# A change to a kernel

A Trainium2 kernel in raw Bass. Each change is traced through the code before it is run; then its result is given, and at the end why.

## The inputs

From the reference program:

~~~python
kernel_name = 'mk_seq_preln_d1_jaxref_r8_c0f7f3'
~~~

The reference program's inputs, by name, type and shape:

~~~text
L0_attn_x: float32 [4, 512, 128]
L0_attn_W_rvk: float32 [384, 128]
L0_attn_W_out: float32 [128, 128]
L0_attn_time_decay: float32 [128]
L0_attn_time_first: float32 [128]
L0_ffn_Wqkv: float32 [6, 128, 3072]
L0_ffn_q_scale: float32 [6, 64]
L0_ffn_k_scale: float32 [6, 64]
L0_ffn_Wo: float32 [6, 1024, 128]
L0_ffn_ln_g: float32 [6, 128]
L0_ffn_ln_b: float32 [6, 128]
L0_ffn_W1: float32 [6, 128, 682]
L0_ffn_b1: float32 [6, 682]
L0_ffn_W2: float32 [6, 341, 128]
L0_ffn_b2: float32 [6, 128]
~~~

## The kernel

This version passes the check below. Parts that the changes do not touch are left out, as marked.

~~~python
from contextlib import ExitStack
import numpy as np
import concourse.bass as bass
from concourse import mybir
F32 = mybir.dt.float32
F32R = mybir.dt.float32r
BF16 = mybir.dt.bfloat16
I32 = mybir.dt.int32
ALU = mybir.AluOpType
ACT = mybir.ActivationFunctionType
AX = mybir.AxisListType
P = 128
BATCH, SEQ = 4, 512
DEPTH, HEADS, DH, WINDOW = 6, 16, 64, 32
INNER = HEADS * DH
NBLK = SEQ // P
NWIN = P // WINDOW
ITEMS = DEPTH * BATCH
BLOCKS = ITEMS * NBLK
CHUNK = 512
HPC = CHUNK // DH
QK_CHUNKS = 2 * INNER // CHUNK
W_CHUNKS = 3 * INNER // CHUNK
CHUNKS = W_CHUNKS
PAIRS = HEADS // 2
DIM_INNER = int(P * 4 * 2 / 3)
HID = [P, P, DIM_INNER - 2 * P]
NHID = len(HID)
QK_SCALE = 8.0
EPS = 1e-5
NEG_BIG = -1e38
MASKED = -1e30
# ... lines 33 to 39 left out
    base = (half + np.float32(0.4 * DH)) / np.float32(1.4 * DH)
# ... lines 41 to 60 left out
def need(eng, sem, value):
    if isinstance(value, int) and value <= 0:
        return
    eng.wait_ge(sem, value)
ROOT_STEPS = 10
def root_step(eng, n, x, y, tmp):
    if n == 0:
        return eng.tensor_scalar(y.bitcast(I32), x.bitcast(I32), -0.5, float(0x5F3759DF), ALU.mult, ALU.add)
    if n % 3 == 1:
        return eng.tensor_tensor(tmp, x, y, ALU.mult)
    if n % 3 == 2:
        return eng.scalar_tensor_tensor(tmp, tmp, -0.5, y, ALU.mult, ALU.mult)
    return eng.scalar_tensor_tensor(y, tmp, 1.5, y, ALU.add, ALU.mult)
def rsqrt(eng, seq, x, y, tmp, signal):
    for n in range(ROOT_STEPS - 1):
        seq(root_step(eng, n, x, y, tmp))
    root_step(eng, ROOT_STEPS - 1, x, y, tmp).then_inc(signal, 1)
class Chain:
    def __init__(self, eng, sem, base=0):
        self.eng, self.sem, self.count, self.base = eng, sem, 0, base
    def __call__(self, instruction):
        instruction.then_inc(self.sem, 1)
        self.count += 1
        self.eng.wait_ge(self.sem, self.base + self.count)
WEIGHT_ORDER = [4, 0, 1, 5, 2, 3]
def weight_columns(n):
    return slice(WEIGHT_ORDER[n] * CHUNK, (WEIGHT_ORDER[n] + 1) * CHUNK)
class SplitWeights:
    def __init__(self, sb, sem):
        self.raw = sb("w_raw", [P, 2, CHUNK])
        self.hi, self.lo = sb("w_hi", [P, 3 * INNER], F32R), sb("w_lo", [P, 3 * INNER], F32R)
        self.tables = sb("tables", [P, 2, 4, NBLK, DH])
        self.raw_loaded = [sem("raw_loaded0"), sem("raw_loaded1")]
        self.hi_ready, self.raw_used, self.tables_ready = sem("w_hi_ready"), sem("raw_used"), sem("tables_ready")
    def load(self, sp, w_qkv, layer, c):
        need(sp, self.raw_used, W_CHUNKS * layer + c - 1)
        sp.dma_start(self.raw[:, c % 2, :],
                     w_qkv[layer, :, weight_columns(c)]).then_inc(self.raw_loaded[c % 2], 16)
    def arrived(self, pool, layer, c):
        pool.wait_ge(self.raw_loaded[c % 2], 16 * (W_CHUNKS // 2) * layer + 16 * (c // 2 + 1))
    def split(self, pool, layer, c):
        cols = weight_columns(c)
        pool.tensor_scalar(self.hi[:, cols], self.raw[:, c % 2, :], 1.0, 0.0, ALU.mult, ALU.add).then_inc(self.hi_ready, 1)
        pool.wait_ge(self.hi_ready, W_CHUNKS * layer + c + 1)
        pool.tensor_tensor(self.lo[:, cols], self.raw[:, c % 2, :], self.hi[:, cols].bitcast(F32),
                           ALU.subtract).then_inc(self.raw_used, 1)
    def make_tables(self, pool, layer, qk_rows, rot):
        for kind in range(4):
            dst, row = self.tables[:, layer % 2, kind, :, :], qk_rows[:, layer, kind, :]
            pool.tensor_tensor(dst, rot[:, kind, :, :],
                               row.unsqueeze(1).to_broadcast([P, NBLK, DH]), ALU.mult).then_inc(self.tables_ready, 1)
def build(nc, x, w_rvk, w_out, time_decay, time_first, w_qkv, q_scale, k_scale, w_o, ln_g, ln_b,
          w_1, b_1, w_2, b_2, ident_in, center_in, rot_in, mask_in, out):
    x_res_dram = nc.dram_tensor("x_res_scratch", (P, BATCH, SEQ), F32, kind="Internal").ap()
    with ExitStack() as whole:
        def sb(name, shape, dt=F32, ctx=whole):
            return ctx.enter_context(nc.sbuf_tensor(name, shape, dt))
        def sem(name, ctx=whole):
            return ctx.enter_context(nc.semaphore(name))
        bank = [whole.enter_context(nc.psum_tensor(f"bank{i}", [P, 512], F32)) for i in range(8)]
# ... lines 121 to 137 left out
def time_mixing(nc, weights, w_qkv, bank, x, w_rvk, w_out, time_decay, time_first, q_scale, k_scale,
                ln_g, ln_b, b_1, b_2, ident_in, center_in, rot_in, mask_in, ident, center,
                mean_col, x_state, vecs, qk_rows, rot, mask_bf, ident_bf, x_res_dram):
    N_TABLE_LOADS = 2 + 2 * 3
    N_VEC = DEPTH * (2 * NHID + 3)
    VECTOR_ROUND = BATCH + 1
    with ExitStack() as ctx:
        def sb(name, shape, dt=F32):
            return ctx.enter_context(nc.sbuf_tensor("mix_" + name, shape, dt))
        def sem(name):
            return ctx.enter_context(nc.semaphore(name))
# ... lines 149 to 161 left out
        var, rstd, nt = (sb(name, [P, BATCH * NBLK]) for name in ("var", "rstd", "nt"))
# ... lines 163 to 184 left out
        def rounds():
            for t in range(BATCH + 2):
                yield tuple(b if 0 <= b < BATCH else None for b in (t, t - 1, t - 2))
# ... lines 188 to 248 left out
        def _(dve):
# ... lines 250 to 269 left out
            for at, (new, mid, old) in enumerate(rounds()):
# ... lines 271 to 281 left out
                if mid is not None:
# ... lines 283 to 285 left out
                    dve.tensor_tensor_scan(pp[:, p, 1:], w_neg[:].to_broadcast([P, SEQ]), k_s[:, p],
                                           NEG_BIG, ALU.add, ALU.max).then_inc(pp_ready, 1)
                    dve.wait_ge(pp_ready, b + 1)
                    prev = pp[:, p, 0:SEQ]
# ... lines 290 to 292 left out
                    dve.scalar_tensor_tensor(pk[:, p], k_s[:, p], first[:], prev, ALU.add,
                                             ALU.max).then_inc(pk_ready, 1)
                    dve.wait_ge(pk_ready, b + 1)
                    need(dve, f_ready, 2 * (b - 1))
# ... lines 297 to 304 left out
                if mid is not None:
# ... lines 306 to 309 left out
                    dve.tensor_tensor_scan(bb[:, p, 1:], e1[:, p], e2[:, p], 0.0, ALU.mult,
                                           ALU.add).then_inc(b_ready, 1)
                    seq(dve.tensor_tensor_scan(aa[:, p, 1:], e1[:, p], e2v[:, p], 0.0, ALU.mult, ALU.add))
                    dve.wait_ge(f_ready, 2 * b + 2)
                    seq(dve.tensor_tensor(f1a[:, p], f1[:, p], aa[:, p, 0:SEQ], ALU.mult))
                    dve.wait_ge(f2v_ready, b + 1)
                    dve.tensor_tensor(num[:, p], f1a[:, p], f2v[:, p], ALU.add).then_inc(dve_seq, 1)
                    seq.count += 1
                    dve.wait_ge(f1b_ready, b + 1)
# ... lines 319 to 321 left out
                    need(dve, o_ready, b - 1)
                    dve.tensor_tensor(rwkv[:, p], num[:, p], rden[:, p], ALU.mult).then_inc(rwkv_ready, 1)
                if old is not None:
                    b, p = old, old % 2
                    dve.wait_ge(bc_ready, b + 1)
                    dve.wait_ge(cen_evac, 2 * b + 2)
                    dve.tensor_tensor(x_state[:, b, :], bank[5][:], xc[:, p], ALU.mult).then_inc(xl_ready, 1)
                if at == 1:
                    dve.wait_ge(loaded_t, 16 * N_TABLE_LOADS)
# ... lines 331 to 376 left out
        def _(pe):
# ... lines 378 to 383 left out
            for at, (new, mid, old) in enumerate(rounds()):
# ... lines 385 to 402 left out
                if new is not None:
                    b, p = new, new % 2
                    need(pe, xt_evac, 2 * b)
                    pe.wait_ge(xn_ready, 4 * b + 4)
                    for j in range(NBLK):
                        mm = pe.transpose(bank[0][:, j * P:(j + 1) * P], xn[:, b * NBLK + j, :], ident[:])
# ... lines 409 to 424 left out
def transformer(nc, bank, weights, w_qkv, w_o, w_1, w_2, ident, center, mean_col, x_state, vecs, qk_rows,
                rot, mask_bf, ident_bf, vec_at):
    B1_UP, B1_GATE, B2, LN_G, LN_B = vec_at
    SLOTS, SLOT_OF, V_SLOTS = 8, [1, 2, 4, 5], {0: 0, 3: 1}
    PAD = WINDOW
    NVEC = 2 * NHID + 3
    VAR_AT = 512 - NBLK
    N_CONST = 5
    with ExitStack() as ctx:
        def sb(name, shape, dt=F32):
            return ctx.enter_context(nc.sbuf_tensor(name, shape, dt))
        def sem(name):
            return ctx.enter_context(nc.semaphore(name))
        xs = sb("xs", [P, SEQ])
        xs_hi, xs_lo = sb("xs_hi", [P, SEQ], F32R), sb("xs_lo", [P, SEQ], F32R)
        w_hi, w_lo, tables = weights.hi, weights.lo, weights.tables
        qk = sb("qk", [P, 2, QK_CHUNKS, CHUNK])
        qk_sin = sb("qk_sin", [P, QK_CHUNKS, CHUNK])
        squares = sb("squares", [P, 2, CHUNK])
        norm2 = sb("norm2", [P, QK_CHUNKS * HPC])
        norm_t = sb("norm_t", [P, QK_CHUNKS * HPC])
        rnorm = sb("rnorm", [P, QK_CHUNKS * HPC])
        q_t = sb("q_t", [P, PAIRS, P])
        k_t = sb("k_t", [P, PAIRS, PAD + SEQ])
        v = sb("v", [P, NBLK, 2, HEADS, DH + 1])
        probs = sb("probs", [P, 2, 2, 512])
        row_max = sb("row_max", [P, 2, HPC])
        p_t = sb("p_t", [P, 2, 4, P])
        row_sum = sb("row_sum", [P, 2, 2, 4])
        o = sb("o", [P, 2, 2, 4, DH])
        o_t = sb("o_t", [P, PAIRS, SEQ])
        w_o_s, w_1_s, w_2_s = sb("w_o_s", [P, PAIRS, P]), sb("w_1_s", [P, 2 * DIM_INNER]), sb("w_2_s", [P, NHID, P])
        vec = sb("vec", [P, NVEC])
        x1, xs2 = sb("x1", [P, SEQ]), sb("xs2", [P, SEQ])
        xc, xsq, xn = sb("xc", [P, SEQ]), sb("xsq", [P, SEQ]), sb("xn", [P, SEQ])
        var, rstd = sb("var", [P, NBLK]), sb("rstd", [P, NBLK])
        var_t = sb("var_t", [P, NBLK])
        gated, hidden = sb("gated", [P, SEQ]), sb("hidden", [P, NHID, SEQ])
        tail_w_loaded = sem("tail_w_loaded")
        chunk_ready, qk_turned, scores_ready = sem("chunk_ready"), sem("qk_turned"), sem("scores_ready")
        p_turned, o_ready, o_turned = sem("p_turned"), sem("o_ready"), sem("o_turned")
        wo_ready, cen_ready, var_ready, rstd_wide = (sem(s) for s in ("wo_ready", "cen_ready", "var_ready", "rstd_wide"))
        gate_ready, up_ready, y_ready = sem("gate_ready"), sem("up_ready"), sem("y_ready")
        v_moved = [sem("v_moved0"), sem("v_moved1")]
        xs_copied = sem("xs_copied")
        chunk_free, qk_evac, exp_ready = sem("chunk_free"), sem("qk_evac"), sem("exp_ready")
        p_evac, o_t_evac = sem("p_evac"), sem("o_t_evac")
        cen_evac, gelu_ready = sem("cen_evac"), sem("gelu_ready")
        xs_ready, rotated, summed, rnorm_ready = (sem(s) for s in ("xs_ready", "rotated", "summed", "rnorm_ready"))
        shifted_ready, o_normed, x1_done, xs2_ready = (sem(s) for s in ("scores_shifted", "o_normed", "x1_done", "xs2_ready"))
        rstd_ready, xn_ready, hidden_ready, x2_done = (sem(s) for s in ("rstd_ready", "xn_ready", "hidden_ready", "x2_done"))
        dve_seq, constants_ready = sem("dve_seq"), sem("constants_ready")
        qk_added, qk_normed = sem("qk_added"), sem("qk_normed")
        raw_used, tables_ready = weights.raw_used, weights.tables_ready
        def batch_slot(item):
            return x_state[:, item % BATCH, :]
        def moved_count(item, t):
            return 48 * item + (16 if t == 0 else 48) if t % 2 == 0 else 64 * item + 32 * (t // 2 + 1)
        def layer_of(item):
            return item // BATCH
        def steps(item, head, tail, back):
            for t in range(NBLK):
                if t - back >= 0:
                    yield (item, t - back, NBLK * item + t - back) if head else None
                else:
                    yield (item - 1, t - back + NBLK, NBLK * item + t - back) if tail else None
        def run(eng, body):
            for item in range(ITEMS + 1):
                body(item, item < ITEMS, item > 0)
        block = ctx.enter_context(nc.Block())
        @block.sync
        def _(sp):
            for layer in range(DEPTH):
                if layer > 0:
                    for c in range(W_CHUNKS):
                        weights.load(sp, w_qkv, layer, c)
                need(sp, x2_done, BATCH * layer)
                sp.dma_start(w_o_s[:], w_o[layer].rearrange("(p r) n -> r p n", r=P)).then_inc(tail_w_loaded, 16)
                sp.dma_start(w_1_s[:], w_1[layer]).then_inc(tail_w_loaded, 16)
                sp.dma_start(w_2_s[:, 0:2, :], w_2[layer, 0:2 * P].rearrange("(j r) n -> r j n", r=P)).then_inc(tail_w_loaded, 16)
                sp.dma_start(w_2_s[0:HID[2], 2, :], w_2[layer, 2 * P:]).then_inc(tail_w_loaded, 16)
        @block.gpsimd
        def _(pool):
            def split_tokens(item, part):
                cols = slice(part * SEQ // 2, (part + 1) * SEQ // 2)
                pool.wait_ge(xs_copied, 3 * (2 * item + part + 1))
                pool.tensor_tensor(xs_lo[:, cols], xs[:, cols],
                                   xs_hi[:, cols].bitcast(F32), ALU.subtract).then_inc(xs_ready, 1)
            split_tokens(0, 0)
            def body(item, head, tail):
                layer = (item + 1) // BATCH
                before_layer = (item + 1) % BATCH == 0 and layer < DEPTH
                for now in steps(item, head, tail, 0):
                    if now is None:
                        continue
                    _, t, g = now
                    par, prepare = t % 2, t == NBLK - 1 and before_layer
                    if t == NBLK - 2 and before_layer:
                        weights.make_tables(pool, layer, qk_rows, rot)
                    for c in range(QK_CHUNKS):
                        if prepare:
                            weights.arrived(pool, layer, c)
                        pool.wait_ge(rotated, QK_CHUNKS * g + c + 1)
                        pool.tensor_tensor(qk[:, par, c, :], qk[:, par, c, :], qk_sin[:, c, :],
                                           ALU.add).then_inc(qk_added, 1)
                        if t == 0 and c == 3:
                            split_tokens(item, 1)
                        if t == NBLK - 1 and c == 1 and item + 1 < ITEMS:
                            split_tokens(item + 1, 0)
                        if prepare:
                            weights.split(pool, layer, c)
                    for c in range(QK_CHUNKS):
                        if prepare and c == 1:
                            weights.arrived(pool, layer, 4)
                        if prepare and c == 2:
                            weights.arrived(pool, layer, 5)
                        if c == 0:
                            pool.wait_ge(rnorm_ready, g + 1)
                        pool.wait_ge(qk_added, QK_CHUNKS * g + c + 1)
                        view = qk[:, par, c, :].rearrange("p (h d) -> p h d", d=DH)
                        pool.tensor_tensor(view, view, rnorm[:, c * HPC:(c + 1) * HPC].unsqueeze(2)
                                           .to_broadcast([P, HPC, DH]), ALU.mult).then_inc(qk_normed, 1)
                        if prepare and c in (1, 2):
                            weights.split(pool, layer, 3 + c)
            run(pool, body)
        @block.vector
        def _(dve):
            seq = Chain(dve, dve_seq)
            half = P // 2
            for z in (xs[:, 0:1], k_t[:, :, 0:PAD], xs2[:, 0:1], v[0:PAD, 0, 0, :, :]):
                dve.memset(z, 0.0).then_inc(constants_ready, 1)
            dve.memset(v[:, :, 1, :, DH:DH + 1], 1.0).then_inc(constants_ready, 1)
            dve.wait_ge(constants_ready, N_CONST)
            roots = {}
            def start_roots(now, tail_item):
                if tail_item is not None:
                    dve.wait_ge(var_ready, tail_item + 1)
                    dve.tensor_scalar(var[:], bank[6][:, VAR_AT:VAR_AT + NBLK], EPS, None, ALU.add).then_inc(dve_seq, 1)
                    seq.count += 1
                if now:
                    _, t, g = now
                    dve.wait_ge(summed, QK_CHUNKS * (g + 1))
                    dve.tensor_scalar(norm2[:], norm2[:], 1e-24, None, ALU.max).then_inc(dve_seq, 1)
                    seq.count += 1
                roots["at"] = seq.base + seq.count
            def advance_roots(now, steps, tail_item):
                tiles = []
                if now:
                    _, t, g = now
                    tiles.append((norm2[:], rnorm[:], norm_t[:], rnorm_ready))
                if tail_item is not None:
                    tiles.append((var[:], rstd[:], var_t[:], rstd_ready))
                for n in steps if tiles else ():
                    dve.wait_ge(dve_seq, roots["at"])
                    if n == 0 and now:
                        need(dve, qk_normed, QK_CHUNKS * g)
                    for x, y, tmp, signal in tiles:
                        last = n == ROOT_STEPS - 1
                        root_step(dve, n, x, y, tmp).then_inc(signal if last else dve_seq, 1)
                        seq.count += 0 if last else 1
                    roots["at"] = seq.base + seq.count
            def rotate(now, item, c):
                _, t, g = now
                def table(k):
                    return tables[:, layer_of(item) % 2, k, t, :]
                kind = 2 * (c // 2)
                dve.wait_ge(chunk_ready, CHUNKS * g + SLOT_OF[c] + 1)
                need(dve, qk_turned, QK_CHUNKS * (g - 2) + c + 1)
                dve.tensor_tensor(qk[:, t % 2, c, :].rearrange("p (h d) -> p h d", d=DH),
                                  bank[SLOT_OF[c] % 2][:].rearrange("p (h d) -> p h d", d=DH),
                                  table(kind).unsqueeze(1).to_broadcast([P, HPC, DH]),
                                  ALU.mult).then_inc(dve_seq, 1)
                seq.count += 1
                need(dve, qk_added, QK_CHUNKS * (g - 1) + c + 1)
                dve.tensor_tensor(
                    qk_sin[:, c, :].rearrange("p (h a d) -> p h a d", a=2, d=DH // 2),
                    bank[SLOT_OF[c] % 2][:].rearrange("p (h a d) -> p h a d", a=2, d=DH // 2)[:, :, ::-1, :],
                    table(kind + 1).rearrange("p (a d) -> p a d", a=2).unsqueeze(1)
                    .to_broadcast([P, HPC, 2, DH // 2]), ALU.mult).then_inc(rotated, 1)
            def sum_squares(now, c):
                _, t, g = now
                dve.wait_ge(chunk_free, CHUNKS * g + SLOT_OF[c] + 1)
                dve.tensor_reduce(norm2[:, c * HPC:(c + 1) * HPC],
                                  squares[:, c % 2, :].rearrange("p (h d) -> p h d", d=DH),
                                  AX.X, ALU.add).then_inc(summed, 1)
            def sums_of(w):
                return bank[6 + w][:, 0:4 * (DH + 1)].rearrange("p (s d) -> p s d", d=DH + 1)
            def invert_sums(now, m, w):
                _, t, g = now
                dve.wait_ge(o_ready, 4 * g + 2 * m + w + 1)
                dve.reciprocal(row_sum[:, m, w, :].unsqueeze(2), sums_of(w)[:, :, DH:DH + 1]).then_inc(dve_seq, 1)
                seq.count += 1
                return seq.base + seq.count
            def normalise(now, m, w, inverted):
                _, t, g = now
                dve.wait_ge(dve_seq, inverted)
                need(dve, o_turned, 2 * (g - 1) + m + 1)
                dve.tensor_tensor(o[:, m, w, :, :], sums_of(w)[:, :, 0:DH],
                                  row_sum[:, m, w, :].unsqueeze(2).to_broadcast([P, 4, DH]),
                                  ALU.mult).then_inc(o_normed, 1)
            def shift_scores(now, r, halfway):
                _, t, g = now
                view = bank[4 + r][:].rearrange("p (s k) -> p s k", k=2 * WINDOW)
                dve.wait_ge(scores_ready, 2 * g + r + 1)
                dve.tensor_reduce(row_max[:, r, :], view, AX.X, ALU.max).then_inc(dve_seq, 1)
                seq.count += 1
                maximum_at = seq.base + seq.count
                halfway()
                dve.wait_ge(dve_seq, maximum_at)
                need(dve, p_turned, 2 * (g - 2) + r + 1)
                dve.tensor_tensor(probs[:, t % 2, r, :].rearrange("p (s k) -> p s k", k=2 * WINDOW),
                                  view, row_max[:, r, :].unsqueeze(2).to_broadcast([P, HPC, 2 * WINDOW]),
                                  ALU.subtract).then_inc(shifted_ready, 1)
            def body(item, head, tail):
                m = item - 1
                for step, (a, b, c) in enumerate(zip(*(steps(item, head, tail, back) for back in range(3)))):
                    ffn = tail and step == NBLK - 1
                    for slot in range(SLOTS):
                        if ffn and 3 <= slot < 3 + NHID:
# ... lines 644 to 647 left out
                            dve.scalar_tensor_tensor(hidden[0:n, j, :], bank[4][0:n, :], vec[0:n, B1_UP + j:B1_UP + j + 1],
                                                     gated[0:n, :], ALU.add, ALU.mult).then_inc(hidden_ready, 1)
                        if tail and step == 2 and slot == 3:
                            seq(dve.tensor_copy(vec[:], vecs[:, :, layer_of(m)]))
                            dve.wait_ge(wo_ready, item)
                            dve.tensor_tensor(x1[:], bank[4][:], batch_slot(m), ALU.add).then_inc(x1_done, 1)
                            dve.wait_ge(x1_done, item)
                            dve.tensor_copy(xs2[half:P, 1:SEQ], x1[half:P, 0:SEQ - 1]).then_inc(xs2_ready, 1)
# ... lines 656 to 670 left out
                        if ffn and slot == 6:
                            dve.wait_ge(y_ready, item)
                            dve.scalar_tensor_tensor(batch_slot(m), bank[5][:], vec[:, B2:B2 + 1], x1[:],
                                                     ALU.add, ALU.add).then_inc(x2_done, 1)
                            dve.wait_ge(x2_done, item)
                        if a and slot == 6:
                            sum_squares(a, 3)
                        if c and 3 <= slot < 7:
                            normalise(c, *place, inverted)
                        if a and slot == 3:
                            sum_squares(a, 1)
                        if a and slot == 5:
                            rotate(a, item, 3)
                        if slot == 6:
                            start_roots(a, root_tail)
                            if b:
                                shift_scores(b, 0, lambda: advance_roots(a, [0], root_tail))
                            else:
                                advance_roots(a, [0], root_tail)
                            advance_roots(a, [1, 2, 3, 4], root_tail)
                        if slot == 7:
                            if b:
                                shift_scores(b, 1, lambda: advance_roots(a, [5], root_tail))
                            else:
                                advance_roots(a, [5], root_tail)
                            advance_roots(a, range(6, ROOT_STEPS), root_tail)
                        if ffn and slot == 1:
                            dve.wait_ge(rstd_wide, item)
                            dve.wait_ge(cen_evac, 2 * item)
                            seq(dve.scalar_tensor_tensor(xn[:], xc[:], vec[:, LN_G:LN_G + 1], bank[4][:],
                                                         ALU.mult, ALU.mult))
                            dve.tensor_scalar(xn[:], xn[:], vec[:, LN_B:LN_B + 1], None, ALU.add).then_inc(xn_ready, 1)
            run(dve, body)
        @block.scalar
        def _(act):
            half = P // 2
            def shift_tokens(item, part):
                xb = batch_slot(item)
                lo, hi = part * SEQ // 2, (part + 1) * SEQ // 2
                before, lo1 = 3 * (2 * item + part), max(lo, 1)
                need(act, xs_ready, 2 * item + part)
                act.copy(xs[0:half, lo:hi], xb[0:half, lo:hi]).then_inc(xs_copied, 1)
                act.copy(xs[half:P, lo1:hi], xb[half:P, lo1 - 1:hi - 1]).then_inc(xs_copied, 1)
                act.wait_ge(xs_copied, before + 2)
                act.copy(xs_hi[:, lo:hi], xs[:, lo:hi]).then_inc(xs_copied, 1)
            act.wait_ge(constants_ready, N_CONST)
            shift_tokens(0, 0)
            def square(now, n):
                _, t, g = now
                act.wait_ge(rotated, QK_CHUNKS * g + n + 1)
                need(act, summed, QK_CHUNKS * g + n - 1)
                act.activation(squares[:, n % 2, :], bank[SLOT_OF[n] % 2][:], ACT.Square).then_inc(chunk_free, 1)
            def take_v(now, slot):
                item, t, g = now
                heads = slice(V_SLOTS[slot] * HPC, (V_SLOTS[slot] + 1) * HPC)
                act.wait_ge(chunk_ready, CHUNKS * g + slot + 1)
                if slot == 0 and item > 0:
                    act.wait_ge(o_ready, 4 * (g - NBLK) + 4)
                    for tt in (t, min(t + 1, NBLK - 1)):
                        act.wait_ge(v_moved[tt % 2], moved_count(item - 1, tt))
                act.copy(v[:, t, 1, heads, 0:DH],
                         bank[slot % 2][:].rearrange("p (h d) -> p h d", d=DH)).then_inc(chunk_free, 1)
            def move_v(now):
                item, t, g = now
                if t >= 2:
                    act.wait_ge(v_moved[t % 2], moved_count(item, t - 2))
                elif item > 0:
                    act.wait_ge(v_moved[t % 2], moved_count(item - 1, t + 2))
                act.wait_ge(chunk_free, CHUNKS * g + 4)
                act.dma_start(v[PAD:P, t, 0, :, :], v[0:P - PAD, t, 1, :, :]).then_inc(v_moved[t % 2], 16)
                if t > 0:
                    act.dma_start(v[0:PAD, t, 0, :, :], v[P - PAD:P, t - 1, 1, :, :]).then_inc(v_moved[t % 2], 16)
            def take_qk(now, n):
                _, t, g = now
                act.wait_ge(qk_turned, QK_CHUNKS * g + n + 1)
                need(act, scores_ready, 2 * g)
                pairs = slice(4 * (n % 2), 4 * (n % 2) + 4)
                dst = q_t[:, pairs, :] if n < 2 else k_t[:, pairs, PAD + P * t:PAD + P * (t + 1)]
                act.copy(dst, bank[2 + n % 2][:].rearrange("p (h d) -> p h d", d=P)).then_inc(qk_evac, 1)
            def exponentiate(now, r):
                _, t, g = now
                act.wait_ge(shifted_ready, 2 * g + r + 1)
                act.activation(probs[:, t % 2, r, :], probs[:, t % 2, r, :], ACT.Exp,
                               scale=QK_SCALE).then_inc(exp_ready, 1)
            def take_probs(now, r):
                _, t, g = now
                act.wait_ge(p_turned, 2 * g + r + 1)
                need(act, o_ready, 4 * g)
                act.copy(p_t[:, r, :, :], bank[2 + r][:].rearrange("p (s q) -> p s q", q=P)).then_inc(p_evac, 1)
            def take_o(now, n, item):
                _, t, g = now
                act.wait_ge(o_turned, 2 * g + n + 1)
                if t == 0 and n == 0:
                    need(act, wo_ready, item)
                dst = o_t[:, :, P * t:P * (t + 1)].rearrange("p a (w m q) -> p w m a q", w=2, q=WINDOW)
                act.copy(dst[:, :, n, :, :],
                         bank[2 + n][:].rearrange("p (w a q) -> p w a q", w=2, q=WINDOW)).then_inc(o_t_evac, 1)
            def body(item, head, tail):
                m = item - 1
                for step, (a, b, c) in enumerate(zip(*(steps(item, head, tail, back) for back in range(3)))):
                    for slot in range(SLOTS):
                        if a and slot == 1 and step == NBLK - 1:
                            act.wait_ge(chunk_ready, CHUNKS * (NBLK * item + NBLK - 1))
                            if item + 1 < ITEMS:
                                shift_tokens(item + 1, 0)
                        if a and slot == 4 and step == 0:
                            shift_tokens(item, 1)
                        if tail and step == NBLK - 1 and 3 <= slot < 3 + NHID:
                            j = slot - 3
                            n = HID[j]
                            act.wait_ge(gate_ready, NHID * m + j + 1)
                            if j > 0:
                                act.wait_ge(hidden_ready, NHID * m + j)
                            act.activation(gated[0:n, :], bank[5][0:n, :], ACT.Gelu,
                                           bias=vec[0:n, B1_GATE + j:B1_GATE + j + 1]).then_inc(gelu_ready, 1)
                        if a and slot == 0:
                            take_v(a, 0)
                        if c and slot == 0:
                            take_probs(c, 0)
                        if a and slot - 1 in SLOT_OF:
                            square(a, SLOT_OF.index(slot - 1))
                        if c and slot == 1:
                            take_probs(c, 1)
                        if tail and step == 2 and slot == 4:
                            act.wait_ge(x1_done, item)
                            act.copy(xs2[0:half, :], x1[0:half, :]).then_inc(xs2_ready, 1)
                        if tail and step == 2 and slot == 5:
                            act.wait_ge(cen_ready, item)
                            act.activation(xsq[:], bank[5][:], ACT.Square).then_inc(cen_evac, 1)
                            act.copy(xc[:], bank[5][:]).then_inc(cen_evac, 1)
                        if b and 2 <= slot < 6:
                            take_qk(b, slot - 2)
                        if b and slot == 7:
                            exponentiate(b, 0)
                        if a and slot == 3:
                            take_v(a, slot)
                        if a and slot == 6:
                            move_v(a)
                        if c and slot >= 6:
                            take_o(c, slot - 6, item)
                        if b and slot == 7:
                            exponentiate(b, 1)
            run(act, body)
        @block.tensor
        def _(pe):
# ... lines 816 to 830 left out
            def turn_qk(now, c, weighed):
                _, t, g = now
                pe.wait_ge(qk_normed, QK_CHUNKS * g + c + 1)
                if c < 2:
                    need(pe, p_evac, 2 * (g - 1) + c + 1)
                else:
                    pe.wait_ge(qk_evac, QK_CHUNKS * g + c - 1)
                for j in range(4):
                    if j == 3 and weighed:
# ... lines 840 to 843 left out
            def turn_probs(now, r):
                _, t, g = now
                pe.wait_ge(exp_ready, 2 * g + r + 1)
                need(pe, o_t_evac, 2 * g - 1 + r)
                for j in range(4):
                    mm = pe.transpose(bank[2 + r][:, j * P:(j + 1) * P],
                                      probs[:, t % 2, r, j * P:(j + 1) * P], ident[:])
                mm.then_inc(p_turned, 1)
            def turn_o(now, m, beside_b):
                _, t, g = now
                pe.wait_ge(o_normed, 4 * g + 2 * m + 2)
                if beside_b:
                    pe.wait_ge(qk_evac, QK_CHUNKS * (g + 1) + m + 3)
                for w in range(2):
                    for s in range(2):
                        mm = pe.transpose(bank[2 + m][:, (2 * w + s) * P:(2 * w + s + 1) * P],
                                          o[:, m, w, 2 * s:2 * s + 2, :].rearrange("p r d -> p (r d)"), ident[:])
                mm.then_inc(o_turned, 1)
            def score(now, r):
                _, t, g = now
                pe.wait_ge(qk_evac, QK_CHUNKS * (g + 1))
                need(pe, shifted_ready, 2 * g + r - 1)
                s_bank = bank[4 + r]
# ... lines 867 to 879 left out
            def before_weigh(now, m, w):
                _, t, g = now
                pe.wait_ge(p_evac, 2 * (g + 1))
                need(pe, o_normed, 4 * g + 2 * m + w - 1)
                if m == w == 0:
                    pe.wait_ge(v_moved[t % 2], moved_count(g // NBLK, t))
            def weigh(now, m, w):
                _, t, g = now
                row = slice(2 * WINDOW * w, 2 * WINDOW * (w + 1))
                for s in range(2):
                    for r in range(2):
                        for h in range(4):
                            quad = 2 * s + r
                            mm = pe.matmul(bank[6 + w][WINDOW * h:WINDOW * (h + 1), quad * (DH + 1):(quad + 1) * (DH + 1)],
                                           p_t[row, r, 2 * s + m, WINDOW * h:WINDOW * (h + 1)],
                                           v[row, t, m, 8 * s + 2 * h + r, :], start=True, stop=True)
                mm.then_inc(o_ready, 1)
            def tail_product(item, step, slot, scored):
# ... lines 898 to 907 left out
                        mm.then_inc(wo_ready, 1)
                if step == 2 and slot == 4:
                    pe.wait_ge(xs2_ready, 2 * item)
                    pe.wait_ge(shifted_ready, scored)
                    pe.matmul(bank[5][:], center[:], xs2[:], start=True, stop=True).then_inc(cen_ready, 1)
                if step == 3 and slot == 1:
                    pe.wait_ge(rstd_ready, item)
                    pe.wait_ge(shifted_ready, scored - 1)
                    for j in range(NBLK):
                        mm = pe.matmul(bank[4][:, j * P:(j + 1) * P], rstd[:, j:j + 1].to_broadcast([P, P]), ident[:],
                                       start=True, stop=True)
                    mm.then_inc(rstd_wide, 1)
                if step == 3 and 2 <= slot < 2 + NHID:
                    j = slot - 2
                    n = HID[j]
                    if j == 0:
                        pe.wait_ge(xn_ready, item)
                        pe.wait_ge(shifted_ready, scored)
                    else:
                        pe.wait_ge(hidden_ready, NHID * m + j)
                    gate = DIM_INNER + j * P
                    pe.matmul(bank[5][0:n, :], w_1_s[:, gate:gate + n], xn[:], start=True, stop=True).then_inc(gate_ready, 1)
                    pe.matmul(bank[4][0:n, :], w_1_s[:, j * P:j * P + n], xn[:], start=True, stop=True).then_inc(up_ready, 1)
                if step == 3 and slot == 5:
                    pe.wait_ge(hidden_ready, NHID * item)
                    for j in range(NHID):
                        n = HID[j]
                        mm = pe.matmul(bank[5][:], w_2_s[0:n, j, :], hidden[0:n, j, :], start=(j == 0), stop=(j == NHID - 1))
                    mm.then_inc(y_ready, 1)
            def body(item, head, tail):
                for step, (a, b, c) in enumerate(zip(*(steps(item, head, tail, back) for back in range(3)))):
                    scored = 2 * (NBLK * item + step - 1) if head else 2 * NBLK * item
                    weighed = NBLK * item + step - 1 if head else NBLK * item
                    for slot in range(SLOTS):
                        if tail and step == 2 and slot == 6:
                            pe.wait_ge(cen_evac, 2 * item)
                            pe.wait_ge(o_normed, 4 * weighed - 1)
                            for j in range(NBLK):
                                mm = pe.matmul(bank[6][:, VAR_AT + j:VAR_AT + j + 1], xsq[:, j * P:(j + 1) * P],
                                               mean_col[:], start=True, stop=True)
                            mm.then_inc(var_ready, 1)
                        if b and slot >= 6:
                            if tail and step == 2 and slot == 6:
                                pe.wait_ge(x1_done, item)
                            if tail and step == 2 and slot == 7:
                                pe.wait_ge(cen_evac, 2 * item)
                            if tail and step == 3 and slot == 7:
                                pe.wait_ge(x2_done, item)
                            score(b, slot - 6)
                        if a and slot < CHUNKS:
                            project(a, item, slot)
                        if c and slot < 2:
                            turn_probs(c, slot)
                        if b and 2 <= slot < 6:
                            turn_qk(b, slot - 2, c)
                        elif c and 2 <= slot < 6:
                            before_weigh(c, *divmod(slot - 2, 2))
                        if c and slot == 6:
                            turn_o(c, 0, b)
                        if c and slot == 7:
                            turn_o(c, 1, b)
                        if c and 2 <= slot < 6:
                            weigh(c, *divmod(slot - 2, 2))
                        if tail:
                            tail_product(item, step, slot, scored)
            run(pe, body)
def finish(nc, bank, ident, x_state, x_res_dram, out):
    with ExitStack() as ctx:
        x_res = ctx.enter_context(nc.sbuf_tensor("f_x_res", [P, BATCH, SEQ], F32))
        total = ctx.enter_context(nc.sbuf_tensor("f_total", [P, BATCH, SEQ], F32))
        o_nat = ctx.enter_context(nc.sbuf_tensor("f_o_nat", [P, BATCH, NBLK, P], F32))
        loaded, added, turned, copied, stored = (ctx.enter_context(nc.semaphore(s)) for s in (
# ... lines 980 to 982 left out
        def _(sp):
            for b in range(BATCH):
                sp.dma_start(x_res[:, b, :], x_res_dram[:, b, :]).then_inc(loaded, 16)
            for b in range(BATCH):
                sp.wait_ge(copied, b + 1)
                sp.dma_start(out[b].rearrange("(j p) c -> p j c", p=P), o_nat[:, b, :, :]).then_inc(stored, 16)
            sp.wait_ge(stored, 16 * BATCH)
        @block.vector
        def _(dve):
            dve.wait_ge(loaded, 16 * BATCH)
            for b in range(BATCH):
                dve.tensor_tensor(total[:, b, :], x_res[:, b, :], x_state[:, b, :], ALU.add).then_inc(added, 1)
        @block.tensor
        def _(pe):
            for b in range(BATCH):
                pe.wait_ge(added, b + 1)
                for j in range(NBLK):
                    mm = pe.transpose(bank[b][:, j * P:(j + 1) * P], total[:, b, j * P:(j + 1) * P], ident[:])
                mm.then_inc(turned, 1)
        @block.scalar
        def _(act):
            for b in range(BATCH):
                act.wait_ge(turned, b + 1)
                act.copy(o_nat[:, b, :, :].rearrange("p j c -> p (j c)"), bank[b][:]).then_inc(copied, 1)
_INS = ["L0_attn_x", "L0_attn_W_rvk", "L0_attn_W_out", "L0_attn_time_decay", "L0_attn_time_first",
        "L0_ffn_Wqkv", "L0_ffn_q_scale", "L0_ffn_k_scale", "L0_ffn_Wo", "L0_ffn_ln_g", "L0_ffn_ln_b",
        "L0_ffn_W1", "L0_ffn_b1", "L0_ffn_W2", "L0_ffn_b2"]
def kernel(**inputs):
# ... lines 1011 to 1020 left out
    for name, a in arrays.items():
        args.append(nc.dram_tensor(name, a.shape, _mybir.dt.from_np(a.dtype), kind="ExternalInput").ap())
    args.append(nc.dram_tensor("out_0", (BATCH, SEQ, P), F32, kind="ExternalOutput").ap())
# ... lines 1024 to 1027 left out
~~~

## The check

Each version is built for the chip and then run in the instruction-level simulator with its race detector on. The run must end, and the outputs must be finite and agree with the reference within bounds. A version can fail by a data race, a semaphore race, a deadlock, NaN or inf, wrong values, a read of memory that it has not written, or a refusal by the build. The simulator fills memory that was never written with NaN and refuses most reads of bytes that still belong to an earlier tile. The race detector takes semaphore waits and drains, with what follows from them, as order. Queue order serves between TensorE's matmuls and transposes, except in the row-tile case below; on another engine it does not order a compute instruction's write after an earlier compute instruction's read, whatever the distance. It also counts as data races, when nothing orders them, two engines on one PSUM bank and 32-partition quadrant, reads included; two matmuls from different row tiles of one tiling mode into one bank and quadrant; and two Pool instructions in which different Q7 cores both read or both write the same 16 partitions, the cores being counted from each operand's start partition. A wait on an engine's compute instruction covers its earlier compute instructions. Most reads of SBUF or PSUM bytes last written under another tensor's name are refused, padding included.

## Change 1, to the kernel above

~~~diff
--- before.py
+++ after.py
@@ -441,9 +441,9 @@
         qk = sb("qk", [P, 2, QK_CHUNKS, CHUNK])
         qk_sin = sb("qk_sin", [P, QK_CHUNKS, CHUNK])
         squares = sb("squares", [P, 2, CHUNK])
-        norm2 = sb("norm2", [P, QK_CHUNKS * HPC])
-        norm_t = sb("norm_t", [P, QK_CHUNKS * HPC])
-        rnorm = sb("rnorm", [P, QK_CHUNKS * HPC])
+        NORMS = QK_CHUNKS * HPC
+        norm2 = sb("norm2", [P, 2, NORMS + NBLK])
+        norm_t, rnorm = (sb(name, [P, NORMS + NBLK]) for name in ("norm_t", "rnorm"))
         q_t = sb("q_t", [P, PAIRS, P])
         k_t = sb("k_t", [P, PAIRS, PAD + SEQ])
         v = sb("v", [P, NBLK, 2, HEADS, DH + 1])
@@ -457,8 +457,7 @@
         vec = sb("vec", [P, NVEC])
         x1, xs2 = sb("x1", [P, SEQ]), sb("xs2", [P, SEQ])
         xc, xsq, xn = sb("xc", [P, SEQ]), sb("xsq", [P, SEQ]), sb("xn", [P, SEQ])
-        var, rstd = sb("var", [P, NBLK]), sb("rstd", [P, NBLK])
-        var_t = sb("var_t", [P, NBLK])
+        rstd = rnorm[:, NORMS:NORMS + NBLK]
         gated, hidden = sb("gated", [P, SEQ]), sb("hidden", [P, NHID, SEQ])
         tail_w_loaded = sem("tail_w_loaded")
         chunk_ready, qk_turned, scores_ready = sem("chunk_ready"), sem("qk_turned"), sem("scores_ready")
@@ -472,9 +471,10 @@
         cen_evac, gelu_ready = sem("cen_evac"), sem("gelu_ready")
         xs_ready, rotated, summed, rnorm_ready = (sem(s) for s in ("xs_ready", "rotated", "summed", "rnorm_ready"))
         shifted_ready, o_normed, x1_done, xs2_ready = (sem(s) for s in ("scores_shifted", "o_normed", "x1_done", "xs2_ready"))
-        rstd_ready, xn_ready, hidden_ready, x2_done = (sem(s) for s in ("rstd_ready", "xn_ready", "hidden_ready", "x2_done"))
+        xn_ready, hidden_ready, x2_done = (sem(s) for s in ("xn_ready", "hidden_ready", "x2_done"))
         dve_seq, constants_ready = sem("dve_seq"), sem("constants_ready")
         qk_added, qk_normed = sem("qk_added"), sem("qk_normed")
+        root_seeded, pool_seq = sem("root_seeded"), sem("pool_seq")
         raw_used, tables_ready = weights.raw_used, weights.tables_ready
         def batch_slot(item):
             return x_state[:, item % BATCH, :]
@@ -511,11 +511,30 @@
                 pool.tensor_tensor(xs_lo[:, cols], xs[:, cols],
                                    xs_hi[:, cols].bitcast(F32), ALU.subtract).then_inc(xs_ready, 1)
             split_tokens(0, 0)
+            seq = Chain(pool, pool_seq)
+            seeded = [0]
+            def refine_roots(now, tail_item):
+                lo = 0 if now else NORMS
+                hi = NORMS if tail_item is None else NORMS + NBLK
+                if lo == hi:
+                    return
+                seeded[0] += 1
+                x, y, s = norm2[:, now[1] % 2 if now else 0, lo:hi], rnorm[:, lo:hi], norm_t[:, lo:hi]
+                pool.wait_ge(root_seeded, seeded[0])
+                for n in range(3):
+                    seq(pool.tensor_tensor(s, x, y, ALU.mult))
+                    seq(pool.tensor_tensor(s, s, y, ALU.mult))
+                    seq(pool.tensor_scalar(s, s, -0.5, 1.5, ALU.mult, ALU.add))
+                    if n < 2:
+                        seq(pool.tensor_tensor(y, s, y, ALU.mult))
+                pool.tensor_tensor(y, s, y, ALU.mult).then_inc(rnorm_ready, 1)
             def body(item, head, tail):
                 layer = (item + 1) // BATCH
                 before_layer = (item + 1) % BATCH == 0 and layer < DEPTH
-                for now in steps(item, head, tail, 0):
+                for step, now in enumerate(steps(item, head, tail, 0)):
+                    root_tail = item - 1 if tail and step == 2 else None
                     if now is None:
+                        refine_roots(None, root_tail)
                         continue
                     _, t, g = now
                     par, prepare = t % 2, t == NBLK - 1 and before_layer
@@ -533,6 +552,7 @@
                             split_tokens(item + 1, 0)
                         if prepare:
                             weights.split(pool, layer, c)
+                    refine_roots(now, root_tail)
                     for c in range(QK_CHUNKS):
                         if prepare and c == 1:
                             weights.arrived(pool, layer, 4)
@@ -555,34 +575,21 @@
                 dve.memset(z, 0.0).then_inc(constants_ready, 1)
             dve.memset(v[:, :, 1, :, DH:DH + 1], 1.0).then_inc(constants_ready, 1)
             dve.wait_ge(constants_ready, N_CONST)
-            roots = {}
-            def start_roots(now, tail_item):
+            def seed_roots(now, tail_item):
+                lo = 0 if now else NORMS
+                hi = NORMS if tail_item is None else NORMS + NBLK
+                if lo == hi:
+                    return
                 if tail_item is not None:
                     dve.wait_ge(var_ready, tail_item + 1)
-                    dve.tensor_scalar(var[:], bank[6][:, VAR_AT:VAR_AT + NBLK], EPS, None, ALU.add).then_inc(dve_seq, 1)
-                    seq.count += 1
+                    need(dve, rstd_wide, tail_item)
+                    seq(dve.tensor_scalar(norm2[:, 0, NORMS:], bank[6][:, VAR_AT:VAR_AT + NBLK], EPS, None, ALU.add))
                 if now:
                     _, t, g = now
                     dve.wait_ge(summed, QK_CHUNKS * (g + 1))
-                    dve.tensor_scalar(norm2[:], norm2[:], 1e-24, None, ALU.max).then_inc(dve_seq, 1)
-                    seq.count += 1
-                roots["at"] = seq.base + seq.count
-            def advance_roots(now, steps, tail_item):
-                tiles = []
-                if now:
-                    _, t, g = now
-                    tiles.append((norm2[:], rnorm[:], norm_t[:], rnorm_ready))
-                if tail_item is not None:
-                    tiles.append((var[:], rstd[:], var_t[:], rstd_ready))
-                for n in steps if tiles else ():
-                    dve.wait_ge(dve_seq, roots["at"])
-                    if n == 0 and now:
-                        need(dve, qk_normed, QK_CHUNKS * g)
-                    for x, y, tmp, signal in tiles:
-                        last = n == ROOT_STEPS - 1
-                        root_step(dve, n, x, y, tmp).then_inc(signal if last else dve_seq, 1)
-                        seq.count += 0 if last else 1
-                    roots["at"] = seq.base + seq.count
+                    need(dve, qk_normed, QK_CHUNKS * g)
+                    seq(dve.tensor_scalar(norm2[:, t % 2, 0:NORMS], norm2[:, t % 2, 0:NORMS], 1e-24, None, ALU.max))
+                root_step(dve, 0, norm2[:, t % 2 if now else 0, lo:hi], rnorm[:, lo:hi], None).then_inc(root_seeded, 1)
             def rotate(now, item, c):
                 _, t, g = now
                 def table(k):
@@ -604,7 +611,7 @@
             def sum_squares(now, c):
                 _, t, g = now
                 dve.wait_ge(chunk_free, CHUNKS * g + SLOT_OF[c] + 1)
-                dve.tensor_reduce(norm2[:, c * HPC:(c + 1) * HPC],
+                dve.tensor_reduce(norm2[:, t % 2, c * HPC:(c + 1) * HPC],
                                   squares[:, c % 2, :].rearrange("p (h d) -> p h d", d=DH),
                                   AX.X, ALU.add).then_inc(summed, 1)
             def sums_of(w):
@@ -622,14 +629,13 @@
                 dve.tensor_tensor(o[:, m, w, :, :], sums_of(w)[:, :, 0:DH],
                                   row_sum[:, m, w, :].unsqueeze(2).to_broadcast([P, 4, DH]),
                                   ALU.mult).then_inc(o_normed, 1)
-            def shift_scores(now, r, halfway):
+            def shift_scores(now, r):
                 _, t, g = now
                 view = bank[4 + r][:].rearrange("p (s k) -> p s k", k=2 * WINDOW)
                 dve.wait_ge(scores_ready, 2 * g + r + 1)
                 dve.tensor_reduce(row_max[:, r, :], view, AX.X, ALU.max).then_inc(dve_seq, 1)
                 seq.count += 1
                 maximum_at = seq.base + seq.count
-                halfway()
                 dve.wait_ge(dve_seq, maximum_at)
                 need(dve, p_turned, 2 * (g - 2) + r + 1)
                 dve.tensor_tensor(probs[:, t % 2, r, :].rearrange("p (s k) -> p s k", k=2 * WINDOW),
@@ -682,18 +688,11 @@
                         if a and slot == 5:
                             rotate(a, item, 3)
                         if slot == 6:
-                            start_roots(a, root_tail)
+                            seed_roots(a, root_tail)
                             if b:
-                                shift_scores(b, 0, lambda: advance_roots(a, [0], root_tail))
-                            else:
-                                advance_roots(a, [0], root_tail)
-                            advance_roots(a, [1, 2, 3, 4], root_tail)
-                        if slot == 7:
-                            if b:
-                                shift_scores(b, 1, lambda: advance_roots(a, [5], root_tail))
-                            else:
-                                advance_roots(a, [5], root_tail)
-                            advance_roots(a, range(6, ROOT_STEPS), root_tail)
+                                shift_scores(b, 0)
+                        if slot == 7 and b:
+                            shift_scores(b, 1)
                         if ffn and slot == 1:
                             dve.wait_ge(rstd_wide, item)
                             dve.wait_ge(cen_evac, 2 * item)
@@ -911,7 +910,7 @@
                     pe.wait_ge(shifted_ready, scored)
                     pe.matmul(bank[5][:], center[:], xs2[:], start=True, stop=True).then_inc(cen_ready, 1)
                 if step == 3 and slot == 1:
-                    pe.wait_ge(rstd_ready, item)
+                    pe.wait_ge(rnorm_ready, min(NBLK * item + 3, BLOCKS + 1))
                     pe.wait_ge(shifted_ready, scored - 1)
                     for j in range(NBLK):
                         mm = pe.matmul(bank[4][:, j * P:(j + 1) * P], rstd[:, j:j + 1].to_broadcast([P, P]), ident[:],
~~~

### Trace

1. The diff, in order.
 - Buffers: `norm2` becomes [P, 2, 36], and `norm_t` and `rnorm` become [P, 36] (NORMS = 4·8 = 32, NBLK = 4). `var`, `rstd` and `var_t` go, and `rstd` is now a view of `rnorm` columns 32:36.
 - Semaphores: `rstd_ready` goes, `root_seeded` and `pool_seq` come.
 - Pool: new `refine_roots`, called between the add loop and the multiply loop, or alone when `now` is None. It uses `norm2`, `rnorm`, `norm_t`, `root_seeded`, `pool_seq`, `rnorm_ready`.
 - DVE: `start_roots`/`advance_roots` become `seed_roots` (bank 6, `norm2`, `rnorm`). `sum_squares` writes half `t % 2`. `shift_scores` loses `halfway`. Slots 6 and 7 lose the root steps and their `dve_seq` waits.
 - PE: the step 3 wait becomes `pe.wait_ge(rnorm_ready, min(NBLK * item + 3, BLOCKS + 1))`.

2. Do the seed and refine counts match? Both sides compute the same `lo`, `hi` and return if equal. Items 0 to 23 give one seed per block: 96. Item 24 has `head` False, so `steps(..., 0)` yields None four times. Steps 0, 1 and 3 have lo = hi = 32 and return, while step 2 has tail 23 and makes number 97. Pool's `root_tail` is `item - 1` at step 2. On DVE the `root_tail` assignment is in omitted lines, which the diff leaves alone. `dve.wait_ge(var_ready, tail_item + 1)`, with PE's variance matmul at step 2 slot 6, fits the same value. Matched: 97 and 97.

3. Does the PE wait name the right refinement? For item 1, step 2 is g = 6; after refine 6 `rnorm_ready` is 7 = 4·1+3. For item 23, g = 94 and the value is 95 = 4·23+3. For item 24, min(99, 97) = 97 is the lone tail refinement. Each of these runs has `hi` = 36, so columns 32:36 are final. Pool's own `rnorm_ready` wait of g + 1 also holds, since nothing but blocks increments it before 97. One engine increments it, in sequence.

4. Are all bytes written before they are read? For t = 2 with a tail, the seed reads `norm2[:, 0, 0:36]`: columns 0:32 come from the four `sum_squares` calls (`summed` ≥ 4(g+1)), and 32:36 from the EPS add. t = 2 selects half 0, the half the add writes. Without a tail only 0:32 is read. `norm_t` is written by the first Pool product before its first read. `root_step` with n = 0 never touches `tmp`, so None is harmless. `t` is evaluated only under `if now`.

5. Can `sum_squares` of block g+2 overwrite the half that Pool still reads for block g? Before it, at slot 6 of step g+1, DVE executes `need(dve, qk_normed, QK_CHUNKS * g)` with that block's index, hence 4(g+1). Those multiplies follow Pool's refine of g and its `rnorm_ready` wait. With g = 0: block 2 writes half 0 after `qk_normed` ≥ 4, which block 0's multiplies give. This also orders DVE's own earlier read of the half, through `root_seeded`, then Pool.

6. Can the seed of g+1 overwrite `rnorm` in use? Columns 0:32 are last read by the multiplies of g, and the same `qk_normed` wait covers them. Columns 32:36 are read by PE, and the next tail m waits `need(dve, rstd_wide, tail_item)`: m earlier broadcasts finished. For m = 0 nothing was there. The same wait protects `norm2[:, 0, 32:36]`, because PE's broadcast had waited for the refinement that read it. At step 3 a seed writes 0:32 and PE reads 32:36, which are different bytes.

7. Pool's internal order. The Trainium skill's GPSIMD reference warns that consecutive Pool instructions are not a barrier between the Q7 cores. Here every operand spans the same partitions from 0, and each step except the last goes through `seq`, which waits on `pool_seq`. The last product increments `rnorm_ready`, and the c = 0 multiply waits on it; so does the next refine's first write of `norm_t`, being later in the queue. After 11 waited steps per call the chain counts 97·11 = 1067, with Pool as the only incrementer. No PSUM operand reaches Pool: DVE first moves the variance to SBUF, which meets the PSUM rule that GpSimd cannot touch that memory.

8. Bank 6. DVE reads the variance after `var_ready`. PE's next write there is `weigh` at step 3 slot 2, in whose wait `4*g - 1` the third normalise of the preceding block lies before the variance read. Is the read itself ordered? Variance add, its `seq` wait, seed, `root_seeded`, refine, `rnorm_ready`, and then PE's wait at step 3 slot 1, in front of slot 2's `weigh`. Closed by the changed wait, for item 24 too.

9. Which orders went with the removed `dve_seq` waits?
 - `row_max[:, r]` is rewritten after `scores_ready` for g+1, and `score` waits for `shifted_ready` ≥ 2(g+1)+r-1 = 2g+r+1, exactly the earlier subtraction.
 - `row_sum` is rewritten after `o_ready`, behind `before_weigh`'s `o_normed` wait of 4g+2m+w-1, which covers the previous reader at 4(g-1)+2m+w+1.
 - `probs` has `p_turned`, `o` has `o_turned`, `qk` has `qk_turned`, `qk_sin` has `qk_added`. `vec` and `x1` follow `dve.wait_ge(x2_done, item)`.
 - `maximum_at` is still waited on before the subtraction. The root seed no longer increments `dve_seq`, nor is it counted, so `seq.count` stays consistent.

10. Formerly `rnorm_ready` and `rstd_ready` also implied DVE's slot 7 work. Who could miss that? PE's bank 4 broadcast names `shifted_ready` ≥ scored-1 itself, the centring product and the gate product name scored, and `score` names its own. The wo product is partly omitted (`tail_product`), so its wait is not judged. The multiplies on `qk` never needed the shifts.

11. Is there a cycle? At step 2, Pool refine g waits for the seed. The seed waits for `var_ready` (PE step 2 slot 6), `summed`, and `qk_normed` of block g-1, which Pool issued earlier. PE's slot 6 waits for `cen_evac` and the third normalise, at DVE slot 5; its `turn_qk` needs block g-1's multiplies, also earlier on Pool. PE's new wait at step 3 needs only Pool's step 2, which needs rotations from PE's step 2 projections. At t = 3 with `prepare`, the refine comes after splits 0 to 3 and asks only for the seed. No arrow points back.

12. Arithmetic: s = x·y·y, then 1.5 - 0.5·s, then y·s, three times, equals root steps 1 to 9. At the floor x = 1e-24, y is about 1e12, x·y about 1e-12, and nothing overflows. Pool `tensor_scalar` with two immediates is already used in `split`. `rstd[:, j:j+1].to_broadcast` slices a view, still within `rnorm`. SBUF grows by 40+4+4-12 = 36 floats, 144 bytes; the full total includes omitted allocations.

13. Weighing: no disagreement in counts, bytes or orders was found. The riskiest new access is Pool reading `norm2` half t % 2 while DVE goes on to later sums; `need(dve, qk_normed, QK_CHUNKS * g)` in `seed_roots` closes it. PE's read of `rnorm` 32:36 is closed by the capped `rnorm_ready` wait and by `rstd_wide`. The forecast is a pass, with the omitted lines as the remaining doubt.

Verdict before the run: it passes the check (chance of passing: 88 in 100).

### Result

The version passed the check. It also gave the right result on a Trainium2 chip.

## Why change 1 passed

A near version failed with a data race:

~~~text
RaceCondition: Single-core race (core 0)
WRITE(norm2) without proper synchronization with prior op READ(norm2) which is Pool instruction #48, but this WRITE is only synchronized with Pool instructions through #40.
Prior Instruction I-849 :  PL TensorTensor wait:S[pool_seq]>=4 out=[dt.float32@norm_t_set:[[36, 128], [1, 32]]] in=[dt.float32@norm2_set:[[36, 128], [1, 32]], dt.float32@rnorm_set:[[36, 128], [1, 32]]] op=AluOpType.mult  update:S[pool_seq]++1
Current Instruction I-5066 : DVE TensorReduce wait:S[chunk_free]>=8 out=[dt.float32@norm2_set:[[36, 128], [1, 8]]] in=[dt.float32@squares_set:[[1024, 128], [64, 8], [1, 64]]] op=AluOpType.add axis=AxisListType.X  update:S[summed]++1
~~~

From that version to this one:

~~~diff
--- before.py
+++ after.py
@@ -443,5 +443,6 @@
         squares = sb("squares", [P, 2, CHUNK])
         NORMS = QK_CHUNKS * HPC
-        norm2, norm_t, rnorm = (sb(name, [P, NORMS + NBLK]) for name in ("norm2", "norm_t", "rnorm"))
+        norm2 = sb("norm2", [P, 2, NORMS + NBLK])
+        norm_t, rnorm = (sb(name, [P, NORMS + NBLK]) for name in ("norm_t", "rnorm"))
         q_t = sb("q_t", [P, PAIRS, P])
         k_t = sb("k_t", [P, PAIRS, PAD + SEQ])
@@ -519,5 +520,5 @@
                     return
                 seeded[0] += 1
-                x, y, s = norm2[:, lo:hi], rnorm[:, lo:hi], norm_t[:, lo:hi]
+                x, y, s = norm2[:, now[1] % 2 if now else 0, lo:hi], rnorm[:, lo:hi], norm_t[:, lo:hi]
                 pool.wait_ge(root_seeded, seeded[0])
                 for n in range(3):
@@ -583,11 +584,11 @@
                     dve.wait_ge(var_ready, tail_item + 1)
                     need(dve, rstd_wide, tail_item)
-                    seq(dve.tensor_scalar(norm2[:, NORMS:], bank[6][:, VAR_AT:VAR_AT + NBLK], EPS, None, ALU.add))
+                    seq(dve.tensor_scalar(norm2[:, 0, NORMS:], bank[6][:, VAR_AT:VAR_AT + NBLK], EPS, None, ALU.add))
                 if now:
                     _, t, g = now
                     dve.wait_ge(summed, QK_CHUNKS * (g + 1))
                     need(dve, qk_normed, QK_CHUNKS * g)
-                    seq(dve.tensor_scalar(norm2[:, 0:NORMS], norm2[:, 0:NORMS], 1e-24, None, ALU.max))
-                root_step(dve, 0, norm2[:, lo:hi], rnorm[:, lo:hi], None).then_inc(root_seeded, 1)
+                    seq(dve.tensor_scalar(norm2[:, t % 2, 0:NORMS], norm2[:, t % 2, 0:NORMS], 1e-24, None, ALU.max))
+                root_step(dve, 0, norm2[:, t % 2 if now else 0, lo:hi], rnorm[:, lo:hi], None).then_inc(root_seeded, 1)
             def rotate(now, item, c):
                 _, t, g = now
@@ -611,5 +612,5 @@
                 _, t, g = now
                 dve.wait_ge(chunk_free, CHUNKS * g + SLOT_OF[c] + 1)
-                dve.tensor_reduce(norm2[:, c * HPC:(c + 1) * HPC],
+                dve.tensor_reduce(norm2[:, t % 2, c * HPC:(c + 1) * HPC],
                                   squares[:, c % 2, :].rearrange("p (h d) -> p h d", d=DH),
                                   AX.X, ALU.add).then_inc(summed, 1)
~~~

The riskiest spot is `norm2`: Pool reads it in all three products `seq(pool.tensor_tensor(s, x, y, ALU.mult))` of a refinement, while DVE goes on to the next block's sums. In the passing version block g+1 sums into the other half, `norm2[:, t % 2, ...]`. Block g+2 returns to the half of block g only after `seed_roots` of g+1 has passed `need(dve, qk_normed, QK_CHUNKS * g)`. With that block's index the value is 4(g+1). Those multiplies follow Pool's refinement of g.

The near version had one half. Its DVE TensorReduce waits `chunk_free` >= 8 = 6·1+1+1, so it is block 1, c = 0, writing 8 columns. The prior READ waits `pool_seq` >= 4, so it is block 0's second x·y. The `qk_normed` wait for block 1 stands only in the later seed, so DVE was ordered through Pool #40 but not #48. The rule comes from the message: a write must be synchronised with an earlier read on another engine.

In the kernel before the change every root step ran on DVE. `dve.wait_ge(dve_seq, roots["at"])` before the step after the last x read protected the tile. The version also gave the right result on the chip.

The trace in hindsight. The forecast was right. Step 5 decided it: block 2 writes half 0 after `qk_normed` ≥ 4, and the near version's race is the case that the halves remove. Recounted: 97 seeds, 97·11 = 1067, PE waits 7, 95 and 97, 144 bytes. Step 2 rested on the left-out `root_tail` assignment. Steps 4 and 5 rested on left-out calls for c = 0 and 2, since only c = 1 and 3 are printed. Step 10 left the wo wait unjudged. The pass and the chip run settle these doubts for this build.

To carry over. When work that reads a tile moves to another engine, find the producer's next write to that tile and check that a wait on the reader comes before that write, not merely before a later use; with two halves, count which block's wait frees each half.
